# A change to a kernel

A Trainium2 kernel in raw Bass. Each change is traced through the code before it is run; then its result is given, and at the end why.

## The inputs

From the reference program:

~~~python
kernel_name = 'mk_gnn_resnorm_d2_gnn_r16_10d177'
~~~

The reference program's inputs, by name, type and shape:

~~~text
x: float32 [6250, 128]
src: int32 [206250]
dst: int32 [206250]
edge_type_4: int32 [206250]
edge_weight: float32 [206250]
L0_gnn_W1: float32 [4, 128, 128]
L0_gnn_b1: float32 [128]
L0_gnn_W2: float32 [4, 128, 128]
L0_gnn_b2: float32 [128]
L0_gnn_W3: float32 [4, 128, 128]
L0_gnn_b3: float32 [128]
L1_gnn_W: float32 [128, 128]
L1_gnn_att_src: float32 [2, 64]
L1_gnn_att_dst: float32 [2, 64]
L1_gnn_bias: float32 [128]
~~~

## The kernel

This version passes the check below. Parts that the changes do not touch are left out, as marked.

~~~python
from contextlib import ExitStack
import concourse.bass as bass
from concourse import mybir
F32, BF16 = mybir.dt.float32, mybir.dt.bfloat16
I32, U32, U16 = mybir.dt.int32, mybir.dt.uint32, mybir.dt.uint16
ALU = mybir.AluOpType
ACT = mybir.ActivationFunctionType
AX = mybir.AxisListType
P = 128
N_NODES, D, N_EDGES, N_TYPES, HEADS = 6250, 128, 206250, 4, 2
HC = D // HEADS
NB = -(-N_NODES // P)
# ... lines 13 to 18 left out
HIST = 26
BW = NB + 1
PARTS = 4
MARK = 1 << 13
GROUPS = [slice(g * 8, min((g + 1) * 8, SPAN)) for g in range(4)]
HALVES = [slice(0, 16), slice(16, SPAN)]
# ... lines 25 to 38 left out
ROW = HEADS * (HC + 1) + HEADS
GAT_W = ROW + HEADS
C = 7
CHUNKS = [slice(c * C, (c + 1) * C) for c in range(NB // C)]
# ... lines 43 to 57 left out
GP = 4
SLOT_SHIFT = (GP * D).bit_length() - 1
# ... lines 60 to 62 left out
ADDS = GRP.steps + 1
DONE_FROM = (3 * CSTEPS + CCOLS) // GP
BATCHES = [range(0, 1)] + [range(n + 1, n + 1 + GP) for n in range(0, NB - 1, GP)]
NBATCH = len(BATCHES)
# ... lines 67 to 73 left out
assert GP * (DONE_FROM + 1) == 3 * CSTEPS + CCOLS + 1 and DONE_FROM + NBATCH < GRP.steps and NB % GP == 1
# ... lines 75 to 81 left out
    def at(self, lag, times=1, plus=0):
        c = (self.base + lag) * times + plus
        return c if self.i is None else self.i * (self.plan.ring * times) + c
# ... lines 85 to 87 left out
def run_steps(eng, plan, behind, ahead, body, last=0):
# ... lines 89 to 97 left out
def wait_apart(eng, sem, value, count):
    eng.wait_ge(sem, value)
    eng.sem_inc(count, 1)
# ... lines 101 to 111 left out
def gnn_kernel(nc, x, src, dst, etype, weight, w1, b1, w2, b2, w3, b3, w_gat, att_src, att_dst,
               bias_gat, out):
    ctx = ExitStack()
    with ctx:
        def sb(name, shape, dt=F32, scope=ctx):
            return scope.enter_context(nc.sbuf_tensor(name, shape, dt))
# ... lines 118 to 120 left out
        counted = nc.dram_tensor("counted", [P, 1], F32).ap()
        by_dst = [nc.dram_tensor(f"by_dst_{n}", [EDGES_PAD + GAT.tiles * P, 1], dt).ap()
                  for n, dt in (("src", I32), ("dst", F32))]
        gcn_tables = [nc.dram_tensor(f"gcn_table{n}", [NB * P * N_TYPES, D], F32).ap() for n in range(2)]
        gat_table = nc.dram_tensor("gat_table", [NB * P + 1, ROW], F32).ap()
        iota = sb("iota", [P, P])
        iota_b = sb("iota_b", [P, P], BF16)
        ident = sb("ident", [P, P])
        ident_b = sb("ident_b", [P, P], BF16)
        before_b = sb("before_b", [P, P], BF16)
        ones_b = sb("ones_b", [P, P], BF16)
        before = sb("before", [P, P])
        ones = sb("ones", [P, P])
        zeros = sb("zeros", [P, NBINS], BF16)
        w_all = sb("w_all", [P, 3, N_TYPES * D])
        w_att = sb("w_att", [P, D])
        w_row = sb("w_row", [P, GAT_W])
        first_idx = sb("first_idx", [P, TURN], U32)
        first_sel = sb("first_sel", [RB, TURN])
        pad_row = sb("pad_row", [1, ROW])
        att_tmp = sb("att_tmp", [P, 2, D])
        bias = sb("bias", [P, 4, D])
        att = sb("att", [P, 2, D])
        inv_deg = sb("inv_deg", [P, NB])
        deg_mask = sb("deg_mask", [P, NB])
        falls_i = sb("falls_i", [1, 1], I32)
        gcn_at = sb("gcn_at", [33, ALL_GROUPS, GP + 1], I32)
        gat_block = sb("gat_block", [1, GAT.groups], I32)
        gat_at = sb("gat_at", [1, GAT.groups, 2], I32)
        gat_need = sb("gat_need", [1, GAT_GROUPS], I32)
        gat_base = sb("gat_base", [P, GAT.groups])
        xs = sb("xs", [P, NB, D])
        nodeT = sb("nodeT", [P, GP, P])
        node = nodeT[:, 2:GP, :]
        rows = sb("rows", [P, 4, N_TYPES * D])
        tile_col = sb("tile_col", [RB, CH * 4])
        iota_n = sb("iota_n", [P, CSTEPS])
        sort = ExitStack()
        src_i = sb("src_i", [P, COLS], I32, sort)
        w_f = sb("w_f", [P, COLS], F32, sort)
        dst_f = sb("dst_f", [P, COLS], F32, sort)
        src_hi = sb("src_hi", [P, COLS, 2], BF16, sort)
        dst_hi = sb("dst_hi", [P, COLS, 2], BF16, sort)
        vals = sb("vals", [P, PARTS, COLS], BF16, sort)
        step_no = sb("step_no", [RB, CH * 4], F32, sort)
        dst_next = sb("dst_next", [P, 1], I32, sort)
        pads = [sb(f"pads{n}", [P, GAT.tiles], dt, sort) for n, dt in (("src", I32), ("dst", F32))]
        falls = sb("falls", [P, 4], F32, sort)
# ... lines 169 to 218 left out
        others = sb("others", [P, 2, P], F32, tail)
        below = sb("below", [P, P], F32, tail)
        base = sb("base", [P, 2], F32, tail)
        at_stage = sb("at_stage", [P, SPAN], U32, tail)
        rec_stage = sb("rec_stage", [P, SPAN, PARTS], BF16, tail)
        pair_stage = [sb(f"pair_stage{n}", [P, SPAN], dt, tail)
                      for n, dt in (("src", I32), ("dst", F32))]
        tail.close()
        sort.close()
        loaded = ExitStack()
        sel = sb("sel", [RB, CH * 4, CCOLS], F32, loaded)
        loaded.close()
        acc_all = sb("acc", [P, NB + GP - 1, GAT_W])
        acc = acc_all[:, 0:NB, :]
        loaded = ExitStack()
        tiles = sb("tiles", [RB, CH * 4, P * PARTS], BF16, loaded)
        field = sb("field", [RB, 2, 3, 4 * P], F32, loaded)
        part_u = sb("part_u", [RB, 3, 4 * P], U16, loaded)
        loaded.close()
        z = sb("z", [P, NB, D])
# ... lines 239 to 244 stand in the diff
        rec_lo = sb("rec_lo", [P, SLOT_TILES], F32, gcn_scope)
        rec_w = sb("rec_w", [P, SLOT_TILES], F32, gcn_scope)
        g_rows = sb("g_rows", [P, RING, D], F32, gcn_scope)
        listing = ExitStack()
        row_no = sb("row_no", [33, CSTEPS], F32, listing)
        row_i = sb("row_i", [33, CSTEPS], I32, listing)
        place_no = sb("place_no", [33, 2, CSTEPS], F32, listing)
        listing.close()
        g_hot = sb("g_hot", [P, 3, GP, P], F32, gcn_scope)
        gcn_scope.close()
        T, R = GAT.tiles, GAT.ring
        e_dst = sb("e_dst", [P, R, T])
        a_lo = sb("a_lo", [P, R, T])
        a_roll = sb("a_roll", [P, ROLL, T, ROW])
        a_rows = sb("a_rows", [P, R, T, ROW])
        a_miss = sb("a_miss", [P, 4, T, P], BF16)
        a_hot = sb("a_hot", [P, R, T, P])
        a_cand = sb("a_cand", [P, 2, HEADS, T, P])
        a_hotT = sb("a_hotT", [P, 2, T, P])
        a_msg = sb("a_msg", [P, 2, T, HEADS * (HC + 1)])
# ... lines 265 to 277 left out
        s_in = {n: sem(f"s_in_{n}") for n in ("src", "dst", "type", "weight", "x", "w", "bias", "next")}
# ... lines 279 to 297 left out
        s_land, s_ghot, s_gpe, s_gadd = (sem(n) for n in ("s_land", "s_ghot", "s_gpe", "s_gadd"))
        s_z = [sem(f"s_z{l}") for l in range(4)]
        s_tT = sem("s_tT")
        s_tc = sem("s_tc")
# ... lines 302 to 304 left out
        s_ln, s_ln2 = sem("s_ln"), sem("s_ln2")
# ... lines 306 to 326 left out
        acc_v = acc[:, :, 0:HEADS * (HC + 1)].rearrange("p b (h c) -> p b h c", h=HEADS)
        def sums_of(j):
            return bank[(2, 3, 5)[j % 3]]
        def spread(ap, shape):
            return ap.to_broadcast(shape)
        def product_bank(b):
            return bank[(1, 6, 7)[b % 3]][:, :]
        def turned(n):
            width = len(BATCHES[n])
            return nodeT[:, 0:width, :].rearrange("p b e -> p (b e)"), bank[4][:, 0:width * P]
        def turns(layer, n):
            return NB + (layer - 1) * NBATCH + n
# ... lines 339 to 346 left out
        def _(sp):
# ... lines 348 to 366 left out
            for l, b in enumerate((b1, b2, b3, bias_gat)):
                sp.dma_start(bias[:, l, :], b.partition_broadcast(P)).then_inc(s_in["bias"], 16)
            for l, a in enumerate((att_src, att_dst)):
                sp.dma_start(att[:, l, :], a.rearrange("h c -> (h c)").partition_broadcast(P)
                             ).then_inc(s_in["bias"], 16)
# ... lines 372 to 388 left out
            def write_table(layer, table):
                for b in range(NB):
                    k = b % 4
                    sp.wait_ge(s_tr, layer * NB + b + 1)
                    width = table.shape[1]
# ... lines 394 to 413 left out
            for c, cs in enumerate(CHUNKS):
                sp.wait_ge(s_one, c + 1)
                sp.dma_start(gat_table[0:NB * P, :].rearrange("(b p) w -> p b w", p=P)[:, cs, :], acc[:, cs, 0:ROW]
                             ).then_inc(s_gtw, 16)
            dst_groups = by_dst[1][0:EDGES_PAD, 0].rearrange("(g p t) -> p g t", p=P, t=T)
            def body(q):
                if q.live(2):
# ... lines 421 to 423 left out
                    sp.dma_start(e_dst[:, q.slot(2), :].unsqueeze(1), dst_groups[:, bass.ds(group, 1), :]
                                 ).then_inc(s_el[q.slot(2)], 16)
                if q.live(0):
# ... lines 427 to 431 left out
                    sp.dma_start(a_rows[:, q.slot(0), :, :].rearrange("p t k -> p (t k)").unsqueeze(1),
# ... lines 433 to 435 left out
            for c, cs in enumerate(CHUNKS):
                sp.wait_ge(s_fin, c + 1)
                if c == len(CHUNKS) - 1:
                    sp.wait_ge(s_last, 1)
                full = min(cs.stop, FULL)
                sp.dma_start(out[cs.start * P:full * P, :].rearrange("(b p) f -> p b f", p=P),
                             xs[:, cs.start:full, :]).then_inc(s_out, 16)
            sp.dma_start(out[FULL * P:, :], xs[0:REST, FULL, :]).then_inc(s_out, 16)
            sp.wait_ge(s_out, 16 * (len(CHUNKS) + 1))
        @block.gpsimd
        def _(pool):
# ... lines 447 to 478 left out
            def place_all(first_op, key, cols, starts_at):
# ... lines 480 to 493 left out
                with pool.Fori(0, BW) as i:
# ... lines 495 to 511 left out
                    done(nc.gpsimd.tensor_tensor(others[:, 1, :], others[:, 0, :], below[:, :], ALU.mult), i)
# ... lines 513 to 520 left out
                    done(nc.gpsimd.tensor_tensor(got[:, :], got[:, :], mine[:, 0:width], ALU.mult), i)
# ... lines 522 to 532 left out
            with pool.If(fell < 1):
                pool.sem_inc(s_paired, 1)
            with pool.Else():
# ... lines 536 to 546 left out
                for c in range(CH):
                    cols = slice(c * CCOLS, (c + 1) * CCOLS)
# ... lines 549 to 561 left out
                place_all(ops, dst_hi[:, :, 0], slice(0, COLS), None)
# ... lines 563 to 576 left out
                pool.sem_inc(s_paired, 1)
            def pass_landed(layer, n):
# ... lines 579 to 581 left out
                pool.sem_inc(s_land, tiles_n)
# ... lines 583 to 611 left out
            for c, cs in enumerate(CHUNKS):
                pool.wait_ge(s_tr, 3 * NB + (c + 1) * C)
                nc.gpsimd.memset(acc_v[:, cs, :, HC:], 1.0).then_inc(s_one, 1)
            pool.wait_ge(s_gtw, 16 * (len(CHUNKS) + 1))
# ... lines 616 to 632 left out
        def _(act):
# ... lines 634 to 636 left out
            nc.scalar.copy(dst_hi[:, :, :], spread(tmp_f[:, :].bitcast(I32).unsqueeze(2), two)).then_inc(s_wide, 1)
            act.wait_ge(s_key, 2)
            nc.scalar.copy(src_hi[:, :, :], spread(src_lo[:, :].unsqueeze(2), two)).then_inc(s_wide, 1)
            act.wait_ge(s_wide, 2)
            for c in range(CH):
                cols = slice(c * CCOLS, (c + 1) * CCOLS)
                for b in range(1, BW + 1):
# ... lines 644 to 646 left out
                    nc.scalar.activation(vals[:, n % 2, 0:CCOLS], src_hi[:, cols, 0], ACT.Relu,
                                         bias=iota[:, b:b + 1], scale=-1.0,
                                         accum_out=fewer[:, c, b + 1:b + 2]).then_inc(s_fewer, 1)
            act.wait_ge(s_sqrt, 1)
            nc.scalar.sqrt(inv_deg[:, :], inv_deg[:, :]).then_inc(s_sqrt, 1)
            act.wait_ge(s_z[0], 1)
            act.wait_ge(s_in["x"], 32)
            def span_body(q):
                if q.live(-1):
                    act.wait_ge(s_sums, q.at(-1, 2, 2))
                    nc.scalar.copy(packed[:, :], bank[4][:, 0:PARTS * BW]).then_inc(s_packed, 1)
                if of_block(q, -2):
# ... lines 659 to 662 left out
                    nc.scalar.activation(rows[:, q.slot(-2), :], bank[5][:, :], ACT.Copy,
                                         scale=inv_deg[:, bass.ds(b, 1)]).then_inc(s_tr, 1)
                if q.live(2):
# ... lines 666 to 668 left out
                    for g, cs in enumerate(GROUPS):
                        act.wait_ge(s_lower, q.at(2, len(GROUPS), g + 1))
                        n = cs.stop - cs.start
                        nc.scalar.copy(ranked[:, w, cs, :].rearrange("p c b -> p (c b)"),
                                       bank[g][:, 0:n * BW]).then_inc(s_ranked, 1)
                if q.live(1):
# ... lines 675 to 680 left out
                    nc.scalar.copy(val2[:, w, :, :, :],
                                   spread(vals[:, :, span].rearrange("p v c -> p c v").unsqueeze(3),
                                          [P, SPAN, PARTS, 2])).then_inc(s_val2, 1)
                if q.live(-1):
                    act.wait_ge(s_turned, q.at(-1, 1, 1))
                    if q.live(-5):
                        act.wait_ge(s_wrote, q.at(-5, 16, 16))
                    nc.scalar.copy(run[:, q.slot(-1), :].rearrange("p (e k) -> p k e", k=PARTS),
                                   bank[7][0:BW, :].rearrange("p (k e) -> p k e", k=PARTS)
                                   ).then_inc(s_run, 1)
                if of_block(q, -1):
                    act.wait_ge(s_tT, q.at(-1, 1, 1))
                    nc.scalar.copy(nodeT[:, q.slot(-1) % 2, :], bank[6][:, P:2 * P]).then_inc(s_tc, 1)
                if of_block(q, 0):
                    nc.scalar.copy(node[:, q.slot(0) % 2, :].unsqueeze(1), xs[:, bass.ds(q.at(0), 1), :]
                                   ).then_inc(s_node, 1)
            run_steps(act, SORT, 6, 3, span_body)
            for c in range(CH):
                steps = slice(c * CSTEPS, (c + 1) * CSTEPS)
                for n, plane in ((1, rec_lo), (2, rec_w)):
                    act.wait_ge(s_flip, 3 * c + n + 1)
# ... lines 702 to 711 stand in the diff
                    nc.scalar.copy(acc[:, b, :], product_bank(b)[:, 0:GAT_W]).then_inc(s_tr, 1)
            def end_layer(layer):
                def rows_of(n):
                    for b in BATCHES[n]:
                        act.wait_ge(s_tm, (layer + 1) * NB + b + 1)
                        act.wait_ge(s_tw[b % 4], 16 * (tw_before(layer + 1, b % 4) + b // 4))
                        nc.scalar.activation(rows[:, b % 4, :], product_bank(b), ACT.Copy,
                                             scale=inv_deg[:, b:b + 1]).then_inc(s_tr, 1)
# ... lines 720 to 736 stand in the diff
                if q.live(2):
                    act.wait_ge(sa["max"], q.at(2, 1, 1))
                    nc.scalar.activation(a_hotT[:, q.slot(2) % 2, :, :], wide[:, q.slot(2) % 2, 0, :, :],
                                         ACT.Identity, bias=1.0, scale=1.0 / BIG).then_inc(sa["hotT"], 1)
                if q.live(4):
                    j, w = q.slot(4), q.slot(4) % 2
                    act.wait_ge(sa["miss"], q.at(4, 1, 1))
                    nc.scalar.activation(a_hot[:, j, :, :], a_miss[:, j % 4, :, :], ACT.Identity,
                                         bias=1.0, scale=-1.0)
                    if q.live(2):
                        act.wait_ge(sa["T"], q.at(2, 1, 1))
                    act.wait_ge(s_ag[j], q.landed(4))
                    for t in range(T):
                        for h in range(HEADS):
                            last = nc.scalar.activation(
                                a_cand[:, w, h, t, :], a_miss[:, j % 4, t, :], ACT.Identity, scale=-BIG,
                                bias=a_rows[:, j, t, ROW - HEADS + h:ROW - HEADS + h + 1])
                    last.then_inc(sa["cand"], 1)
                if q.live(2):
                    act.wait_ge(sa["m4"], q.at(2, 1, 1))
                    nc.scalar.activation(a_scale[:, q.slot(2), :], a_drop[:, q.slot(2), :], ACT.Exp
                                         ).then_inc(sa["scale"], 1)
                if q.live(0):
                    act.wait_ge(sa["e3"], q.at(0, 1, 1))
                    if q.live(-1):
                        act.wait_ge(sa["msg"], q.at(-1, 1, 1))
                    nc.scalar.activation(p_ps[:, q.slot(0), :, :], a_l[:, q.slot(0), :, :], ACT.Exp
                                         ).then_inc(sa["p"], 1)
            run_steps(act, GAT, 2, 5, body)
            act.wait_ge(s_den, 1)
            for c in DIVIDED:
                for b in range(c * C, (c + 1) * C):
                    for h in range(HEADS):
                        half = acc_v[:, b, h, 0:HC]
                        last = nc.scalar.activation(half, half, ACT.Copy, scale=z[:, b, h:h + 1])
# ... lines 772 to 778 stand in the diff
                        last = nc.scalar.activation(xs[:, b, :], xs[:, b, :], ACT.Identity,
                                                    scale=mv[:, b, 1:2], bias=mv[:, b, 0:1])
                    last.then_inc(s_fin, 1)
        @block.tensor
        def _(pe):
            pe.wait_ge(s_const, 2)
            pe.wait_ge(s_hot, 1)
            nc.tensor.matmul(bank[1][:, 256:256 + BW], lo_hot[:, 0, 0, :], zeros[:, 0:BW],
                             start=True, stop=False).then_inc(s_cnt, 1)
            with pe.Fori(0, COLS // (2 * HIST)) as i:
                for h in range(2):
                    pe.wait_ge(s_hot, i * 2 + h + 1)
                    for c in range(HIST):
                        last = nc.tensor.matmul(bank[1][:, 256:256 + BW], lo_hot[:, h, c, :],
                                                hi_hot[:, h, c, :], start=False, stop=False,
)
                    last.then_inc(s_cnt, 1)
            nc.tensor.matmul(bank[1][:, 256:256 + BW], lo_hot[:, 0, 0, :], zeros[:, 0:BW],
                             start=False, stop=True).then_inc(s_cnt, 1)
            pe.wait_ge(s_plan, 1)
# ... lines 799 to 842 left out
            def body(q):
                if q.live(3):
# ... lines 845 to 847 left out
                    if of_block(q, -2):
                        pe.wait_ge(s_tc, q.at(-2, 1, 1))
# ... lines 850 to 852 left out
                if q.live(2):
                    pe.wait_ge(s_first, q.at(2, 1, 1))
                    for g, cs in enumerate(GROUPS):
                        if q.live(1):
                            pe.wait_ge(s_ranked, q.at(1, len(GROUPS), g + 1))
                        n = cs.stop - cs.start
                        flat = bank[g][:, 0:n * BW]
                        nc.tensor.matmul(flat, before_b[:, :],
                                         hot[:, q.slot(2), cs, :].rearrange("p c b -> p (c b)"),
                                         start=True, stop=False)
                        for i, c in enumerate(range(cs.start, cs.stop)):
                            last = nc.tensor.matmul(bank[g][:, i * BW:(i + 1) * BW],
                                                    starts[:, q.slot(2) % 2, c:c + 1].to_broadcast([BW, P]),
                                                    ident_b[0:BW, 0:BW], start=False,
                                                    stop=(c == cs.stop - 1))
# ... lines 868 to 877 left out
                if q.live(0):
                    for h, cs in enumerate(HALVES):
                        pe.wait_ge(s_pv, q.at(0, 2, h + 1))
                        for n, c in enumerate(range(cs.start, cs.stop)):
# ... lines 882 to 885 left out
                if of_block(q, -1):
# ... lines 887 to 889 left out
                    nc.tensor.transpose(bank[6][:, P:2 * P], node[:, q.slot(-1) % 2, :], ident[:, :]
                                        ).then_inc(s_tT, 1)
                if of_block(q, -1):
                    pe.wait_ge(s_tc, q.at(-1, 1, 1))
# ... lines 894 to 936 left out
            def sum_gcn(layer):
                ahead = []
                def turn(n):
                    pe.wait_ge(s_z[layer + 1], BATCHES[n].stop)
                    if n:
                        pe.wait_ge(s_tc, turns(layer + 1, n - 1) + 1)
                    for i, b in enumerate(BATCHES[n]):
                        last = nc.tensor.transpose(bank[4][:, i * P:(i + 1) * P], z[:, b, :], ident[:, :])
                    last.then_inc(s_tT, 1)
                def products(n):
                    pe.wait_ge(s_tc, turns(layer + 1, n) + 1)
# ... lines 948 to 950 left out
                    for i, b in enumerate(BATCHES[n]):
                        if b >= 3:
                            pe.wait_ge(s_tr, (layer + 1) * NB + b - 2)
                        nc.tensor.matmul(product_bank(b)[:, 0:weights.shape[1]], nodeT[:, i, :], weights,
                                         start=True, stop=True).then_inc(s_tm, 1)
                def body(q):
# ... lines 957 to 959 left out
                    if n == NBATCH and layer < 2:
                        products(n - 1)
                    add_up(q, ahead.pop() if n >= 1 else places_of(q))
                    if 0 <= n < NBATCH:
# ... lines 964 to 971 left out
                def places_of(q):
                    _, values = nc.values_load_multi_w_load_instructions(
                        gcn_at[32:33, bass.ds(q.at(0), 1), :].rearrange("p g k -> p (g k)"),
                        engines=(mybir.EngineType.PE,), min_val=0, max_val=(RING - 1) * GP * D,
                        skip_runtime_bounds_check_because="a slot of the ring, and a block less its group's first")
                    return values
                def add_up(q, values):
                    j = q.slot(0)
                    tile = values[GP] & TILE_MASK
                    if q.live(-3) or layer:
                        pe.wait_ge(s_gadd, q.at(-3, 1, ADDS * layer + 2))
                    nc.tensor.matmul(sums_of(j)[:, :], zeros[0:1, 0:1].to_broadcast([1, P]),
                                     zeros[0:1, 0:1].to_broadcast([1, GP * D]), start=True, stop=False)
                    pe.wait_ge(s_ghot, q.at(0, 1, GRP.steps * layer + 1))
                    pe.wait_ge(s_land, tile + (CH * CCOLS * layer + 1))
                    for k in range(GP):
                        slot, place = values[k] >> SLOT_SHIFT, values[k] & (GP - 1) * D
                        last = nc.tensor.matmul(sums_of(j)[:, bass.ds(place, D)], g_hot[:, j % 3, k, :],
# ... lines 990 to 992 left out
                run_steps(pe, GRP, 3, 0, body, NBATCH + 1)
# ... lines 994 to 1014 left out
                        last = nc.tensor.matmul(pv_ps(j), a_hot[:, j, t, :],
                                                a_msg[:, j % 2, t, :], start=(t == 0), stop=(t == T - 1))
                    last.then_inc(sa["pv"], 1)
                if q.live(2):
                    j = q.slot(2)
                    pe.wait_ge(sa["pair"], q.at(2, 1, 1))
                    pe.wait_ge(sa["hotT"], q.at(2, 1, 1))
                    for t in range(T):
                        last = nc.tensor.matmul(node_ps(j)[:, t * 4:(t + 1) * 4], a_hotT[:, j % 2, t, :],
                                                a_pair[:, j, :], start=True, stop=True)
                    last.then_inc(sa["node"], 1)
            run_steps(pe, GAT, 2, 5, body)
        @block.vector
        def _(dve):
            V = nc.vector
            chain = Chain(dve, s_chain)
            V.memset(src_i[:, LAST_COLS:], PAD_NODE).then_inc(s_fill, 1)
            V.memset(dst_i[:, LAST_COLS:], PAD_NODE).then_inc(s_fill, 1)
            V.memset(type_i[:, LAST_COLS:], 0).then_inc(s_fill, 1)
            V.memset(w_f[:, LAST_COLS:], 0.0).then_inc(s_fill, 1)
            V.memset(xs[:, FULL, :], 0.0).then_inc(s_fill, 1)
# ... lines 1036 to 1041 stand in the diff
            def one_hot(out, key, table):
                rows_n, width = out.shape[1], out.shape[2]
                shape = [P, rows_n, width // 2, 2]
                return V.tensor_tensor(out.rearrange("p c (k j) -> p c k j", j=2),
                                       spread(table[:, 0:width].rearrange("p (k j) -> p k j", j=2).unsqueeze(1), shape),
                                       spread(key.unsqueeze(2), shape), ALU.is_equal)
            dve.wait_ge(s_const, 2)
            V.tensor_copy(ident_b[:, :], ident[:, :])
            V.tensor_copy(before_b[:, :], before[:, :])
            chain(V.tensor_copy(ones_b[:, :], ones[:, :]))
            two = [P, COLS, 2]
            dve.wait_ge(s_in["dst"], 48)
            low = dst_f[:, :].bitcast(I32)
            V.tensor_scalar(tmp_f[:, :].bitcast(I32), dst_i[:, :], 7, None, ALU.logical_shift_right
                            ).then_inc(s_key, 1)
            chain(V.tensor_scalar(low, dst_i[:, :], P - 1, None, ALU.bitwise_and))
            chain(V.tensor_copy(dst_lo[:, :, :], spread(low.unsqueeze(2), two)))
            dve.wait_ge(s_wide, 1)
            def hots(i, h):
                cs = bass.ds(i * (2 * HIST) + h * HIST, HIST)
                one_hot(lo_hot[:, h, :, :], dst_lo[:, cs, :], iota_b)
                one_hot(hi_hot[:, h, :, :], dst_hi[:, cs, :], iota_b).then_inc(s_hot, 1)
# ... lines 1064 to 1073 left out
            dve.sem_inc(s_plan, 1)
            chain(V.tensor_scalar(inv_deg[:, :], deg_f[:, :], 1.0, None, ALU.max))
            chain(V.tensor_scalar(deg_mask[:, :], deg_f[:, :], 0.0, None, ALU.is_gt))
            dve.wait_ge(s_fewer, CH * BW)
            dve.sem_inc(s_sqrt, 1)
            chain(V.memset(fewer[:, :, 0:2], 0.0))
            chain(V.scalar_tensor_tensor(src_count[:, :, :], fewer[:, :, 1:BW + 1], -2.0, fewer[:, :, 0:BW],
                                         ALU.mult, ALU.add))
            chain(V.tensor_tensor(src_count[:, :, :], src_count[:, :, :], fewer[:, :, 2:], ALU.add))
            dve.sem_inc(s_count, 1)
# ... lines 1084 to 1093 left out
            dve.sem_inc(s_plan, 1)
            dve.wait_ge(s_counted, 1)
            chain(V.tensor_copy(block_n[:, :], bank[6][0:BW, 0:CH]))
            dve.sem_inc(s_count, 1)
            dve.wait_ge(s_sqrt, 2)
            chain(V.reciprocal(inv_deg[:, :], inv_deg[:, :]))
            chain(V.tensor_tensor(inv_deg[:, :], inv_deg[:, :], deg_mask[:, :], ALU.mult))
            dve.sem_inc(s_z[0], 1)
            chain(V.tensor_copy(dst_f[:, :], dst_i[:, :]))
            dve.sem_inc(s_dst, 1)
# ... lines 1104 to 1110 left out
            dve.sem_inc(s_plan, 1)
# ... lines 1112 to 1115 left out
            chain(V.scalar_tensor_tensor(block_at[:, :], bin_at[:, :], float(P), bank[7][0:BW, 0:CH],
                                         ALU.mult, ALU.add))
# ... lines 1118 to 1125 left out
            def plan_groups():
                dve.wait_ge(s_planned, 3)
                chain(V.tensor_scalar(gat_base[:, :], bank[0][:, 0:GAT.groups], float(P), -float(P), ALU.mult, ALU.add))
# ... lines 1129 to 1137 left out
            def code_sources():
                chain(V.scalar_tensor_tensor(type_i[:, :], type_i[:, :], float(P), top, ALU.mult, ALU.add))
                chain(V.tensor_scalar(src_lo[:, :], src_i[:, :], P - 1, MARK, ALU.bitwise_and, ALU.bitwise_or))
                chain(V.tensor_tensor(codes[:, 2, :], type_i[:, :], src_lo[:, :], ALU.add))
                dve.sem_inc(s_vals, 1)
            V.memset(most[:, :], 0.0).then_inc(s_at, 1)
            def body(q):
                k3, w3, w1, w0 = q.slot(3), q.slot(3) % 2, q.slot(1) % 2, q.slot(0) % 2
                def weigh(h):
                    cs = HALVES[h]
                    n = cs.stop - cs.start
                    shape = [P, n, PARTS, BW // 2, 2]
                    return V.tensor_tensor(
                        v_hot[:, h, 0:n, :, :].rearrange("p c v (k j) -> p c v k j", j=2),
                        spread(hot[:, q.slot(0), cs, :].rearrange("p c (k j) -> p c k j", j=2).unsqueeze(2), shape),
                        spread(val2[:, w0, cs, :, :].unsqueeze(3), shape), ALU.mult).then_inc(s_pv, 1)
                def put(h):
                    cs = HALVES[h]
                    n = cs.stop - cs.start
                    if q.live(-1):
                        dve.wait_ge(s_sums, q.at(-1, 2, h + 1))
                    one_hot(p_hot[:, h, 0:n, :], pos[:, w0, cs, :], iota_b)
                if q.live(1):
                    dve.wait_ge(s_keys, q.at(1, 1, 1))
                    dve.wait_ge(s_ranked, q.at(1, len(GROUPS), len(GROUPS)))
                    V.tensor_tensor(picked[:, :, :], ranked[:, w1, :, :], hot[:, q.slot(1), :, :], ALU.mult
# ... lines 1164 to 1208 left out
                if q.live(1):
                    dve.wait_ge(s_pos, q.at(1, 3, 3))
                    V.tensor_copy(pos[:, w1, :, :], spread(pos_f[:, w1, :].unsqueeze(2), [P, SPAN, 2])
# ... lines 1212 to 1229 left out
            chain(V.tensor_tensor(start_diag[:, :, :], spread(ident[0:BW, 0:BW].unsqueeze(1), [BW, CH, BW]),
                                  spread(block_at[:, :].unsqueeze(2), [BW, CH, BW]), ALU.mult))
            dve.sem_inc(s_count, 1)
# ... lines 1233 to 1241 left out
            dve.sem_inc(s_tiled, 1)
# ... lines 1243 to 1245 left out
            dve.sem_inc(s_count, 1)
            dve.wait_ge(s_counted, 4)
            chain(V.tensor_copy(falls_i[:, :], bank[3][0:1, 0:1]))
            dve.sem_inc(s_list, 1)
# ... lines 1250 to 1253 left out
            dve.sem_inc(s_starts, 1)
# ... lines 1255 to 1260 left out
            chain(V.scalar_tensor_tensor(idx, idx, float(N_TYPES), part_0[:, :], ALU.mult, ALU.add))
            dve.sem_inc(s_field0, 1)
# ... lines 1263 to 1265 left out
            dve.wait_ge(s_in["bias"], 96)
# ... lines 1267 to 1270 left out
            chain(V.tensor_tensor(att_tmp[:, :, :], spread(w_att[:, :].unsqueeze(1), [P, 2, D]),
                                  att[:, :, :], ALU.mult))
# ... lines 1273 to 1275 left out
            dve.sem_inc(s_row, 1)
# ... lines 1277 to 1283 left out
            def decode(c):
                code = tiles[:, 4 * c:4 * c + 4, :].rearrange("p s (e k) -> p k (s e)", k=PARTS).bitcast(U16)
                idx, lo, w = (field[:, c % 2, n, :] for n in range(3))
                rest = slice(0 if c else P, 4 * P)
# ... lines 1288 to 1294 left out
                chain(V.scalar_tensor_tensor(idx[:, rest], idx[:, rest], float(N_TYPES), part_u[:, 0, rest],
                                             ALU.mult, ALU.add))
                dve.sem_inc(s_field, 1)
# ... lines 1298 to 1303 left out
                dve.sem_inc(s_field, 1)
# ... lines 1305 to 1316 left out
            def list_tiles(c):
# ... lines 1318 to 1322 left out
                chain(V.tensor_scalar(at, begun_blocks[32:33, c, :], float(D), None, ALU.mult))
                chain(V.tensor_tensor(by_group(off), by_group(at),
                                      spread(by_group(at)[:, :, 0:1], [1, CSTEPS // GP, GP]), ALU.subtract))
                dve.sem_inc(s_count, 1)
                chain(V.tensor_scalar(row, row, float(c * CCOLS + CCOLS - 1), None, ALU.min))
                chain(V.tensor_scalar(turn, row, 705.0, None, ALU.mult))
                V.tensor_copy(groups_of[:, c, :, GP], by_group(row)[:, :, GP - 1])
                chain(V.tensor_scalar(turn, turn, 16, None, ALU.logical_shift_right))
                chain(V.scalar_tensor_tensor(at, turn, -float(RING), row, ALU.mult, ALU.add))
                chain(V.scalar_tensor_tensor(groups_of[:, c, :, 0:GP], by_group(at), float(GP * D), by_group(off),
                                             ALU.mult, ALU.add))
# ... lines 1334 to 1337 left out
            chain(V.tensor_scalar(gat_block[:, :], gat_base[0:1, :], 1.0 / P, None, ALU.mult))
# ... lines 1339 to 1343 left out
            dve.sem_inc(s_count, 1)
# ... lines 1345 to 1350 left out
            def blocks_of(ap):
                _, values = nc.values_load_multi_w_load_instructions(
                    ap, engines=(mybir.EngineType.DVE,), min_val=0, max_val=NB - 1,
                    skip_runtime_bounds_check_because="a count of 1 to NB begun blocks, less one")
                return values
            def layer_gcn(layer):
                adds = ADDS * layer
                V.memset(acc_all[:, :, 0:D], 0.0).then_inc(s_gadd, 1)
                blocks = []
                def hot(q):
                    if q.live(2):
                        j = q.slot(2) % 3
                        if q.live(-1) or layer:
                            dve.wait_ge(s_gpe, q.at(-1, 1, GRP.steps * layer + 1))
                        for k in range(GP):
                            step = bass.ds(q.at(2, GP, k), 1)
                            last = V.tensor_scalar(g_hot[:, j, k, :], iota_ps, rec_lo[:, step], rec_w[:, step],
                                                   ALU.is_equal, ALU.mult)
                        last.then_inc(s_ghot, 1)
                def body(q):
                    n = q.base - DONE_FROM if q.i is None else -1
                    if layer < 2 or not 0 <= n < NBATCH:
                        hot(q)
                    if q.live(0):
                        j = q.slot(0)
                        if j % 3 == 0:
                            blocks[:] = blocks_of(gcn_at[0:1, bass.ds(q.at(0), 3), 0])
                        dve.wait_ge(s_gpe, q.at(0, 1, GRP.steps * layer + 1))
                        dst_ap = acc_all[:, bass.ds(blocks[j % 3], GP), 0:D]
# ... lines 1380 to 1424 stand in the diff
                chain(V.scalar_tensor_tensor(z[:, bs, :], xs[:, bs, :], 0.0, xs[:, bs, :],
                                             ALU.not_equal, ALU.mult))
                dve.sem_inc(s_z[3], len(BATCHES[n]))
            def third(n):
                bs = slice(BATCHES[n].start, BATCHES[n].stop)
                dve.wait_ge(s_ln2, n + 1)
                chain(V.reciprocal(mv[:, bs, 1], mv[:, bs, 1]))
                chain(V.scalar_tensor_tensor(mv[:, bs, 0], mv[:, bs, 0], -1.0, mv[:, bs, 1],
                                             ALU.mult, ALU.mult))
                dve.sem_inc(s_third, 1)
            for layer in range(3):
                layer_gcn(layer)
            chain(V.tensor_tensor(xs[:, :, :], xs[:, :, :], spread(bias[:, 3, :].unsqueeze(1), [P, NB, D]),
                                  ALU.add))
            dve.wait_ge(s_tr, 3 * NB + NB)
            V.tensor_copy(state[:, :, 0, :], acc[:, :, ROW - HEADS:ROW])
            chain(V.tensor_copy(state[:, :, 1, :], acc[:, :, ROW:]))
            first = z[:, :, 0:HEADS]
            chain(V.tensor_tensor(first, state[:, :, 0, :], state[:, :, 1, :], ALU.add))
            chain(V.scalar_tensor_tensor(state[:, :, 2, :], first, 0.2, first, ALU.mult, ALU.max))
            dve.sem_inc(sa["add"], 1)
            def body(q):
                m, e, h, j, k = q.slot(2), q.slot(0), q.slot(4), q.slot(-1), q.slot(-2)
                def miss(n):
                    ts = slice(2 * n, 2 * n + 2)
                    return V.tensor_tensor(a_miss[:, h % 4, ts, :], spread(iota_ps.unsqueeze(1), [P, 2, P]),
                                           spread(a_lo[:, h, ts].unsqueeze(2), [P, 2, P]), ALU.not_equal)
# ... lines 1452 to 1463 left out
                if q.live(2):
                    dve.wait_ge(sa["max"], q.at(2, 1, 1))
                    V.tensor_tensor(top_src, top_src, a_max[:, m, :].unsqueeze(1), ALU.max
# ... lines 1467 to 1472 left out
                if q.live(2):
                    dve.wait_ge(sa["m1"], q.at(2, 1, 1))
                    V.tensor_tensor(a_sum[:, m, :].unsqueeze(1), top_src, a_dst, ALU.add
                                    ).then_inc(sa["m2"], 1)
                if q.live(0):
                    dve.wait_ge(sa["e1"], q.at(0, 1, 1))
                    V.scalar_tensor_tensor(a_l[:, e, :, :], a_z[:, e, :, :], 0.2, a_z[:, e, :, :],
                                           ALU.mult, ALU.max).then_inc(sa["e2"], 1)
                if q.live(4):
                    miss(1).then_inc(sa["miss"], 1)
                if q.live(2):
                    dve.wait_ge(sa["m2"], q.at(2, 1, 1))
                    V.scalar_tensor_tensor(a_top[:, m, :], a_sum[:, m, :], 0.2, a_sum[:, m, :],
                                           ALU.mult, ALU.max).then_inc(sa["m3"], 1)
                if q.live(0):
                    dve.wait_ge(sa["e2"], q.at(0, 1, 1))
                    V.tensor_tensor(a_l[:, e, :, :], a_l[:, e, :, :], n[:, :, HEADS:], ALU.subtract
                                    ).then_inc(sa["e3"], 1)
                if q.live(2):
                    dve.wait_ge(sa["m3"], q.at(2, 1, 1))
                    V.tensor_tensor(a_drop[:, m, :].unsqueeze(1), top, a_top[:, m, :].unsqueeze(1),
                                    ALU.subtract).then_inc(sa["m4"], 1)
                if q.live(-1):
                    dve.wait_ge(sa["p"], q.at(-1, 1, 1))
                    V.scalar_tensor_tensor(
                        a_msg[:, j % 2, :, :].rearrange("p t (h c) -> p t h c", h=HEADS),
                        spread(p_ps[:, j, :, :].unsqueeze(3), [P, T, HEADS, HC + 1]), 1.0,
                        a_rows[:, j, :, 0:ROW - HEADS].rearrange("p t (h c) -> p t h c", h=HEADS),
                        ALU.min, ALU.mult).then_inc(sa["msg"], 1)
                if q.live(2):
                    dve.wait_ge(sa["m4"], q.at(2, 1, 1))
                    V.tensor_scalar(top, a_top[:, m, :].unsqueeze(1), 1.0, None, ALU.mult
                                    ).then_inc(sa["m5"], 1)
                if q.i is None and q.base == GAT.steps:
                    dve.wait_ge(sa["add"], q.at(-2, 1, 1))
# ... lines 1508 to 1514 stand in the diff
                    return V.scalar_tensor_tensor(part, part, a_scale[:, k, h:h + 1],
                                                  pv_ps(k)[:, hs].unsqueeze(1), ALU.mult, ALU.add)
                if q.live(-2):
                    dve.wait_ge(sa["scale"], q.at(-2, 1, 1))
                    dve.wait_ge(sa["pv"], q.at(-2, 1, 1))
                    if q.live(1):
                        dve.wait_ge(sa["node"], q.at(1, 1, 1))
                    dve.wait_ge(sa["add"], q.at(-2, 1, 1))
                    add(0)
                if q.live(2):
                    dve.wait_ge(sa["m5"], q.at(2, 1, 1))
                    V.tensor_scalar(a_pair[:, m, :].unsqueeze(1), dst_top, 1.0, None, ALU.mult
                                    ).then_inc(sa["pair"], 1)
                if q.live(-2):
                    add(1).then_inc(sa["add"], 1)
                if q.live(5):
                    l = q.slot(5)
                    dve.wait_ge(s_el[l], q.landed(5))
                    V.tensor_scalar(a_lo[:, l, :], e_dst[:, l, :],
                                    gat_base[:, bass.ds(q.at(5), 1)], None, ALU.subtract).then_inc(sa["lo"], 1)
            def quotients(bs):
                den = z[:, bs, 0:HEADS]
                chain(V.tensor_scalar(den, acc_v[:, bs, :, HC], 1e-16, None, ALU.add))
                chain(V.reciprocal(den, den))
            def divide(cs):
                for b in range(cs.start, cs.stop):
                    for h in range(HEADS):
                        half = xs[:, b, h * HC:(h + 1) * HC]
                        last = V.scalar_tensor_tensor(half, acc_v[:, b, h, 0:HC], z[:, b, h:h + 1], half,
                                                      ALU.mult, ALU.add)
                chain(last)
            run_steps(dve, GAT, 2, 5, body)
            dve.wait_ge(sa["add"], GAT.steps + 1)
            quotients(slice(NB - C, NB))
            for c in range(1, len(CHUNKS) + 1):
                if c < len(CHUNKS):
                    cs = CHUNKS[c]
                    if c in DIVIDED:
                        dve.wait_ge(s_divided, c - DIVIDED[0] + 1)
                        xs_v = xs[:, cs, :].rearrange("p b (h c) -> p b h c", h=HEADS)
# ... lines 1555 to 1561 stand in the diff
                chain(V.scalar_tensor_tensor(mv[:, cs, 0], mv[:, cs, 0], -1.0, mv[:, cs, 1],
                                             ALU.mult, ALU.mult))
                dve.sem_inc(s_den, 1)
            for b in range(NB - DVE_LAST, NB):
                last = V.tensor_scalar(xs[:, b, :], xs[:, b, :], mv[:, b, 1:2], mv[:, b, 0:1], ALU.mult, ALU.add)
            last.then_inc(s_last, 1)
_INS = ["x", "src", "dst", "edge_type_4", "edge_weight", "L0_gnn_W1", "L0_gnn_b1", "L0_gnn_W2",
        "L0_gnn_b2", "L0_gnn_W3", "L0_gnn_b3", "L1_gnn_W", "L1_gnn_att_src", "L1_gnn_att_dst",
        "L1_gnn_bias"]
def kernel(**inputs):
    import numpy as _np
    import concourse.bacc as _bacc
    from concourse import mybir as _mybir
    from concourse.bass_utils import run_bass_kernel_spmd as _run
    nc = _bacc.Bacc("TRN2", target_bir_lowering=False, num_devices=1)
    arrays, args = {}, []
    for name in _INS:
        a = _np.ascontiguousarray(inputs[name])
        arrays[f"in_{name}"] = a
        args.append(nc.dram_tensor(f"in_{name}", a.shape, _mybir.dt.from_np(a.dtype),
                                   kind="ExternalInput").ap())
    out = nc.dram_tensor("out_x", (N_NODES, D), F32, kind="ExternalOutput").ap()
# ... lines 1584 to 1586 left out
~~~

## The check

Each version is built for the chip and then run in the instruction-level simulator with its race detector on. The run must end, and the outputs must be finite and agree with the reference within bounds. A version can fail by a data race, a semaphore race, a deadlock, NaN or inf, wrong values, a read of memory that it has not written, or a refusal by the build. The simulator fills memory that was never written with NaN and refuses most reads of bytes that still belong to an earlier tile.

## Change 1, to the kernel above

~~~diff
--- before.py
+++ after.py
@@ -239,6 +239,7 @@
         part_0 = sb("part_0", [RB, P], U16)
         stats = sb("stats", [P, NB, 6])
         mv = sb("mv", [P, NB, 2])
+        eps = sb("eps", [P, 2])
         src_plane = sb("src_plane", [P, GAT_GROUPS * GAT.tiles], I32)
         gcn_scope = ExitStack()
         rec_idx = sb("rec_idx", [P, CH * CCOLS], U32, gcn_scope)
@@ -702,10 +703,10 @@
                     nc.scalar.copy(plane[:, steps], plane_bank(c, n)[:, 0:CSTEPS]).then_inc(s_rec, 1)
             act.wait_ge(s_rec, 2 * CH)
             act.wait_ge(s_count, 9)
-            def ln_sqrt(n, blocks):
+            def ln_sqrt(n, blocks, constant):
                 cs = slice(blocks.start, blocks.stop)
                 act.wait_ge(s_ln, n + 1)
-                nc.scalar.sqrt(mv[:, cs, 1], mv[:, cs, 1]).then_inc(s_ln2, 1)
+                nc.scalar.activation(mv[:, cs, 1], mv[:, cs, 1], ACT.Sqrt, bias=constant).then_inc(s_ln2, 1)
             def gat_rows(n):
                 for b in BATCHES[n]:
                     act.wait_ge(s_tm, 3 * NB + b + 1)
@@ -720,17 +721,20 @@
                 for n in range(NBATCH + 1):
                     if n >= 1 and layer < 2:
                         rows_of(n - 1)
-                    if n >= 1 and layer == 2:
-                        act.wait_ge(s_tT, turns(3, n - 1) + 1)
-                        nc.scalar.copy(*turned(n - 1)).then_inc(s_tc, 1)
-                        gat_rows(n - 1)
+                    if n < NBATCH and layer < 2:
+                        act.wait_ge(s_tT, turns(layer + 1, n) + 1)
+                        nc.scalar.copy(*turned(n)).then_inc(s_tc, 1)
                     if n < NBATCH and layer == 2:
-                        ln_sqrt(n, BATCHES[n])
+                        ln_sqrt(n, BATCHES[n], eps[:, 0:1])
                         act.wait_ge(s_third, n + 1)
                         for b in BATCHES[n]:
                             last = nc.scalar.activation(xs[:, b, :], xs[:, b, :], ACT.Identity,
                                                         scale=mv[:, b, 1:2], bias=mv[:, b, 0:1])
                         last.then_inc(s_added, 1)
+                    if n >= 1 and layer == 2:
+                        act.wait_ge(s_tT, turns(3, n - 1) + 1)
+                        nc.scalar.copy(*turned(n - 1)).then_inc(s_tc, 1)
+                        gat_rows(n - 1)
             for layer in range(3):
                 end_layer(layer)
             def body(q):
@@ -772,7 +776,7 @@
                 last.then_inc(s_divided, 1)
             for c in range(len(CHUNKS) + 1):
                 if c < len(CHUNKS):
-                    ln_sqrt(NBATCH + c, CHUNKS[c])
+                    ln_sqrt(NBATCH + c, CHUNKS[c], eps[:, 1:2])
                 if c >= 1:
                     act.wait_ge(s_den, 1 + c)
                     for b in range((c - 1) * C, min(c * C, NB - DVE_LAST)):
@@ -1036,6 +1040,8 @@
             V.memset(pads[0][:, :], PAD_NODE)
             V.memset(pads[1][:, :], float(PAD_NODE)).then_inc(s_fill, 1)
             V.memset(dst_next[:, :], PAD_NODE).then_inc(s_fill, 1)
+            V.memset(eps[:, 0:1], 16.0 * 1e-5)
+            V.memset(eps[:, 1:2], 1e-5)
             V.memset(zeros[:, :], 0.0).then_inc(s_fill, 1)
             def pairs(ap, shape):
                 return spread(ap.unsqueeze(2), shape)
@@ -1380,45 +1386,40 @@
                         dve.wait_ge(s_gadd, q.at(0, 1, adds + 1))
                         V.tensor_tensor(dst_ap, dst_ap, sums_of(j).rearrange("p (k d) -> p k d", k=GP), ALU.add
                                         ).then_inc(s_gadd, 1)
+                        if 0 <= n < NBATCH:
+                            dve.wait_ge(s_gadd, q.at(0, 1, adds + 2))
+                            next_z(layer, slice(BATCHES[n].start, BATCHES[n].stop))
                         if layer == 2 and 1 <= n <= NBATCH:
                             masked(n - 1)
                         if 0 <= n < NBATCH:
-                            dve.wait_ge(s_gadd, q.at(0, 1, adds + 2))
-                            next_z(layer, slice(BATCHES[n].start, BATCHES[n].stop))
                             if layer < 2:
-                                dve.wait_ge(s_tT, turns(layer + 1, n) + 1)
-                                V.tensor_copy(*turned(n)).then_inc(s_tc, 1)
                                 if n == NBATCH - 1:
                                     chain(V.scalar_tensor_tensor(xs[:, :, :], xs[:, :, :], 1.0 if layer else 5.0,
                                                                  z[:, :, :], ALU.mult, ALU.add))
                             else:
-                                ln_stats(BATCHES[n], 16.0 * 1e-5)
+                                ln_stats(BATCHES[n])
                                 hot(q)
                                 third(n)
                 run_steps(dve, GRP, 3, 2, body, NBATCH + 1)
                 dve.wait_ge(s_gadd, adds + ADDS)
             def next_z(layer, bs):
-                shape = [P, bs.stop - bs.start, D]
-                chain(V.tensor_tensor(z[:, bs, :], acc[:, bs, 0:D],
-                                      spread(inv_deg[:, bs].unsqueeze(2), shape), ALU.mult))
-                chain(V.tensor_tensor(z[:, bs, :], z[:, bs, :],
-                                      spread(bias[:, layer, :].unsqueeze(1), shape), ALU.add))
+                for b in range(bs.start, bs.stop):
+                    last = V.scalar_tensor_tensor(z[:, b, :], acc[:, b, 0:D], inv_deg[:, b:b + 1],
+                                                  bias[:, layer, :], ALU.mult, ALU.add)
+                chain(last)
                 chain(V.scalar_tensor_tensor(z[:, bs, :], z[:, bs, :], 0.01, z[:, bs, :],
                                              ALU.mult, ALU.max))
                 if layer < 2:
-                    dve.sem_inc(s_z[layer + 1], shape[1])
+                    dve.sem_inc(s_z[layer + 1], bs.stop - bs.start)
                 else:
                     chain(V.tensor_tensor(xs[:, bs, :], xs[:, bs, :], z[:, bs, :], ALU.add))
-            def ln_stats(blocks, eps):
+            def ln_stats(blocks):
                 for b in blocks:
                     last = V.bn_stats(stats[:, b, :], xs[:, b, :])
                 chain(last)
                 for b in blocks:
                     last = V.bn_aggr(mv[:, b, :], stats[:, b, :])
-                chain(last)
-                var = mv[:, blocks.start:blocks.stop, 1]
-                chain(V.tensor_scalar(var, var, eps, None, ALU.add))
-                dve.sem_inc(s_ln, 1)
+                last.then_inc(s_ln, 1)
             def masked(n):
                 bs = slice(BATCHES[n].start, BATCHES[n].stop)
                 dve.wait_ge(s_added, n + 1)
@@ -1508,7 +1509,7 @@
                     quotients(slice(0, NB - C))
                     dve.sem_inc(s_den, 1)
                     divide(CHUNKS[0])
-                    ln_stats(range(C), 1e-5)
+                    ln_stats(range(C))
                 def add(h):
                     hs = slice(h * (HC + 1), (h + 1) * (HC + 1))
                     part = acc[:, bass.ds(b2, 1), hs]
@@ -1555,7 +1556,7 @@
                         chain(V.tensor_tensor(xs_v, xs_v, acc_v[:, cs, :, 0:HC], ALU.add))
                     else:
                         divide(cs)
-                    ln_stats(range(cs.start, cs.stop), 1e-5)
+                    ln_stats(range(cs.start, cs.stop))
                 cs = CHUNKS[c - 1]
                 dve.wait_ge(s_ln2, NBATCH + c)
                 chain(V.reciprocal(mv[:, cs, 1], mv[:, cs, 1]))
~~~

### Trace

1. Hunks in order.
 - `eps = sb("eps", [P, 2])` after `mv`: 8 bytes per partition, default scope `ctx`.
 - `ln_sqrt` takes a bias operand; ScalarE reads `mv` and `eps`, incrementing `s_ln2`.
 - `end_layer`: ScalarE takes the layer 0 and 1 copies from bank 4 to `nodeT` (`s_tT`, `s_tc`). In layer 2, `ln_sqrt(n)` and the normalise now precede the turn copy and `gat_rows(n-1)`.
 - The final loop passes `eps[:, 1:2]`.
 - VectorE: two early memsets of `eps`, between those of `dst_next` and `zeros`.
 - `layer_gcn`: `next_z` before `masked`; the `s_tT` wait and copy are removed.
 - `next_z`: one fused op per block.
 - `ln_stats`: no epsilon add; the last `bn_aggr` increments `s_ln`. Two callers are adjusted.

2. Moved copy, layers 0 and 1: can it deadlock? ScalarE trip n=0 waits `turns(1,0)+1 = NB+1` on `s_tT`, copies, and raises `s_tc` to NB+1. `products(0)` needs exactly that count. Trip 1 runs `rows_of(0)`, waiting `s_tm` for block 0, then copies turn 1. `turn(1)` on TensorE waits `s_tc >= turns(1,0)+1`, met in trip 0. Within a batch, `products` waits `s_tr` for block b-3, which `rows_of` supplies block by block. Trip NBATCH runs `rows_of(NBATCH-1)`, fed by the printed `products(n - 1)` at `n == NBATCH`. No cycle appears in either order of the unseen lines 964-971.

3. Overwrite of `nodeT` by that copy: `rows_of(n-1)` has waited for `s_tm` of every product of batch n-1, the previous readers. For n >= 1, bank 4 is rewritten only after `turn(n)` waits for the previous `s_tc`. Both are closed by those waits.

4. The removed VectorE wait on `s_tT` also ordered reads of `z` by the transposes before the next layer's `next_z`. Is that order lost? VectorE waits `s_gpe` at `GRP.steps * layer + 1` plus the step before each add of the next layer. That increment comes from a matmul issued after those transposes, and the Trainium skill's TensorE page says matmuls start and complete in program order. The order survives.

5. Layer 2 reorder. VectorE at step n does add n, `next_z(n)`, then `masked(n-1)` waiting `s_added >= n`. ScalarE trip n-1 raises that before its own turn copy. Then `ln_stats(n)`, and `hot`, which waits only for step n-1's `s_gpe`, then `third(n)`. ScalarE trip n gets `s_ln = n+1`, raises `s_ln2`, gets `s_third`, raises `s_added`, and only then waits `s_tT` for turn n-1. The source of turn n-1 is `masked(n-1)`, already issued at VectorE step n. For n=0 there is no mask or turn; for n=NBATCH only mask, turn and `gat_rows`. Batches n and n-1 of `z` and `xs` are disjoint, so moving `next_z` earlier does not collide.

6. `next_z` fused op: `acc[:, b, 0:D]` times `inv_deg[:, b:b+1]` plus `bias[:, layer, :]`, all in SBUF from partition 0, one `[P,1]` scalar. Shapes are [128,128], and the result is the old expression. The leaky maximum follows `chain(last)`; VectorE is strict FIFO, so waiting for the last op covers its block predecessors.

7. `ln_stats`: `last.then_inc(s_ln, 1)` fires on completion of the final `bn_aggr`. `third` and the final reciprocal wait `s_ln2`, which follows that `s_ln`. Totals are unchanged: NBATCH increments plus one per chunk. The form `activation(..., ACT.Sqrt, bias=constant)` with a `[P,1]` pointer is legal on ScalarE, and the Trainium skill's ScalarE page gives `func(scale * in + bias)`, so the epsilon lands inside the root.

8. Who writes `eps` before its first read, and do those bytes survive? The writers are `V.memset(eps[:, 0:1], 16.0 * 1e-5)` and `V.memset(eps[:, 1:2], 1e-5)`, at the very start. The first read is `ln_sqrt(0, ...)` in layer 2, after the whole sort. The allocation order decides this. `sort = ExitStack()` opens and takes `src_i`, `w_f`, `dst_f`, `src_hi`, `dst_hi`, `vals` and more. Then `sort.close()` releases them, and only afterwards do `acc_all`, `z`, `part_0`, `stats`, `mv` and now `eps` get addresses. So `eps` stands in the region freed by the sort, unlike `zeros`, `xs` and `bias`, which precede `sort`.

9. Does it stand past the end of that region? From the sort base: `acc_all` is (49+3) * 134 * 4 = 27872 bytes; `z` is 49 * 128 * 4 = 25088; `part_0` 256; `stats` 49 * 24 = 1176; `mv` 392. The sum is 54784, apart from padding, so `eps` lies near byte 54.8K. The sort's printed part, with COLS a multiple of 52 covering 206250/128 (so at least 1612), is `src_i`, `w_f`, `dst_f`, `src_hi`, `dst_hi` at 6448 each and `vals` at 12896: 45136 bytes.

10. Tensors used in the sort but declared elsewhere include `dst_i`, `type_i`, `lo_hot` (2 * 26 * 128 * 2 = 13312 bytes), `hi_hot`, `dst_lo`, `hot`, `v_hot`, `p_hot` and `tmp_f`. Lines 169-218 are left out, so which one covers byte 54784 is not visible, but the last 9.6K is far less than those need. The region reaches past `eps`.

11. Consequence. The memsets land in a sort buffer's bytes before the sort; the sort's own writes then replace them, and nothing writes `eps` again. When ScalarE executes `ln_sqrt(0, BATCHES[0], eps[:, 0:1])`, the bytes hold another tensor's data. If the covering buffer is one that a load fills at the start, the memset also races with that DMA, since nothing printed orders the two; that depends on unseen lines. If the read were allowed, the bias under the root would be sort leftovers, giving wrong values or NaN.

12. Weighing: the schedule changes on `s_tc`, `s_tT`, `s_ln` and `s_added` all close. The fault is where `eps` lives: initialised before the sort, in space that the sort uses. The stale read occurs on every schedule; the race with a load, which would be met earlier, is possible only for some layouts. The forecast is a failure at the read of `eps`, as bytes of another tile, with a data race as the main alternative.

Verdict before the run: it reads memory that it has not written, or goes out of bounds (chance of passing: 8 in 100).

### Result

The version read memory that it had not written, or went out of bounds.

~~~text
RuntimeError: Attempt to read data for sbuf tensor eps (id: 108) accessed memory that's potentially conflicting with
  - field (line 117, 
~~~

## Trying a fix

Steps 8 and 11 found this fault. The message's `eps` (id: 108) is read where `field`, a tensor of the later `loaded` scope, also lay; the rest of the message is cut. The early memsets need bytes no closed scope shares, so `eps` belongs before `sort = ExitStack()`.

~~~diff
--- before.py
+++ after.py
@@ -156,4 +156,5 @@
         tile_col = sb("tile_col", [RB, CH * 4])
         iota_n = sb("iota_n", [P, CSTEPS])
+        eps = sb("eps", [P, 2])
         sort = ExitStack()
         src_i = sb("src_i", [P, COLS], I32, sort)
@@ -240,5 +241,4 @@
         stats = sb("stats", [P, NB, 6])
         mv = sb("mv", [P, NB, 2])
-        eps = sb("eps", [P, 2])
         src_plane = sb("src_plane", [P, GAT_GROUPS * GAT.tiles], I32)
         gcn_scope = ExitStack()
~~~

Allocated before `sort` from `ctx`, `eps` shares bytes with nothing, so both memsets last until `ln_sqrt`. The later `s_ln` orders them before ScalarE's read. The late layout keeps its total, but the sort's peak grows by 8 bytes plus any padding, which could overflow if it was full. A fault in the moved copies or in the left-out lines 964 to 971 could still show. A pass is likely. Chance of passing: 84 in 100.

The patched version passed the check.

The run confirms the placement: with `eps` ahead of `sort`, the refused read is gone and nothing behind it fails, the moved copies included; the patched version was not run on a chip. The patch cures the fault and adds no wait. It gives up nothing of the change, only 8 bytes, padding aside, of the space that the sort may use. Any line of `ctx` before `sort`, such as one beside `zeros`, would serve.

## Why change 1 failed

The rule comes from the check: most reads of bytes that still belong to an earlier tile are refused. Before the change no such bytes were needed, since `ln_stats` took epsilon as an immediate in `V.tensor_scalar(var, var, eps, None, ALU.add)`.

A chip would likely be harmed (not run): the bias under the root would be leftovers of `field` or of the sort, because one SBUF address holds only the last write.

The trace in hindsight. The forecast was right: step 8 gave the order of allocation and step 11 the lost initial values. Step 1 miscounts: the diff adjusts three calls of `ln_stats`, not two. Recounted: 27872, 54784 and 45136 agree, though the 45136 of step 9 leaves out smaller printed tensors of `sort` (`step_no`, `dst_next`, `pads`, `falls`). Step 8 looked only at `sort`; the tensor that the message names, `field`, belongs to `loaded`, whose lines were printed. Step 10 rested on left-out lines for the covering buffer, and step 11's race with a load was a guess that the result does not show. The copies of steps 2 to 4, the reorder of step 5 and the fused ops and epsilon of steps 6 and 7 all stand in the patched version, which passed, so their conclusions hold there.

To carry over. When a tensor initialised at the start of a kernel is added among scoped allocations, compare its offset with every scope already closed above its line, and check that the last writer of those bytes before its first read is its own memset.
